# A change to a kernel

A Trainium2 kernel in raw Bass. Each change is traced through the code before it is run; then its result is given, and at the end why.

## The inputs

The reference program's inputs, by name, type and shape:

~~~text
L0_attn_hidden_states: float32 [16, 256, 128]
L0_attn_Wq: float32 [128, 128]
L0_attn_bq: float32 [128]
L0_attn_Wk: float32 [128, 128]
L0_attn_bk: float32 [128]
L0_attn_Wv: float32 [128, 128]
L0_attn_bv: float32 [128]
L0_attn_W1: float32 [128, 128]
L0_attn_b1: float32 [128]
L0_attn_W2: float32 [128, 16]
L0_attn_b2: float32 [16]
L0_ffn_router_w: float32 [32, 128]
L0_ffn_router_bias: float32 [32]
L0_ffn_gate_w: float32 [32, 128, 128]
L0_ffn_up_w: float32 [32, 128, 128]
L0_ffn_down_w: float32 [32, 128, 128]
L0_ffn_sgate_w: float32 [512, 128]
L0_ffn_sup_w: float32 [512, 128]
L0_ffn_sdown_w: float32 [128, 512]
L1_attn_ln1_g: float32 [128]
L1_attn_ln1_b: float32 [128]
L1_attn_ln2_g: float32 [128]
L1_attn_ln2_b: float32 [128]
L1_attn_time_decay: float32 [128]
L1_attn_time_first: float32 [128]
L1_attn_time_mix_k: float32 [128]
L1_attn_time_mix_v: float32 [128]
L1_attn_time_mix_r: float32 [128]
L1_attn_att_Wk: float32 [128, 128]
L1_attn_att_Wv: float32 [128, 128]
L1_attn_att_Wr: float32 [128, 128]
L1_attn_att_Wo: float32 [128, 128]
L1_attn_cm_k: float32 [128]
L1_attn_cm_r: float32 [128]
L1_attn_ffn_Wk: float32 [512, 128]
L1_attn_ffn_Wr: float32 [128, 128]
L1_attn_ffn_Wv: float32 [128, 512]
L1_ffn_shared_w1: float32 [512, 128]
L1_ffn_shared_w2: float32 [128, 512]
L1_ffn_experts_w1: float32 [8, 512, 128]
L1_ffn_experts_w2: float32 [8, 128, 512]
L1_ffn_gate_w: float32 [8, 128]
~~~

## The kernel

This version passes the check below. Parts that the changes do not touch are left out, as marked.

~~~python
import itertools
from contextlib import ExitStack
import numpy as np
import concourse.bass as bass
from concourse import mybir
F32 = mybir.dt.float32
F32R = mybir.dt.float32r
BF16 = mybir.dt.bfloat16
I32 = mybir.dt.int32
ALU = mybir.AluOpType
ACT = mybir.ActivationFunctionType
AX = mybir.AxisListType
P = 128
NB, T = 16, 256
TILES = NB * T // P
GROUPS = 8
TPG = TILES // GROUPS
GW = TPG * P
BPG = GW // T
TPB = T // P
N = TILES * P
HEADS, HD = 16, 8
HR = 32
LO, HI = 16, 16
VC = 2 * HD + 2
PARTS = 3
HQ = 4
E0, K0, SH0 = 32, 4, 4
E1, K1, CH1 = 8, 2, 4
ROWS0 = -(-(K0 * TILES // 2 + E0 - 1) // TPG) * GW
ROWS1 = -(-(K1 * TILES // 2 + E1 - 1) // TPG) * GW
CH_RWKV = 4
RWKV_IN = ("ln1_g", "ln1_b", "ln2_g", "ln2_b", "time_decay", "time_first", "time_mix_k", "time_mix_v", "time_mix_r",
           "cm_k", "cm_r", "att_Wk", "att_Wv", "att_Wr", "att_Wo", "ffn_Wr")
LN_EPS = 1e-5
STD_EPS = 1e-6
ROOT_SEED = 1597463007.0
ROOT_STEPS = 3
FROM = 1
XPARTS = 4
NEVER = -1e38
OUTSIDE = -3e38
def at(tile, start, size=P):
    return tile[:, bass.ds(start, size)]
def pipelined(eng, n, step):
    assert n % 2 == 0
    step(0, 0)
    with eng.Fori(0, n // 2 - 1) as i2:
        step(i2 * 2 + 1, 1)
        step(i2 * 2 + 2, 0)
    step(n - 1, 1)
    step(n, 0)
def is_at(i, n):
    return isinstance(i, int) and i == n
def groups(eng, group):
    group(0, True)
    with eng.Fori(1, GROUPS) as g:
        group(g, False)
def together(*streams):
    streams = list(streams)
    while streams:
        for x in list(streams):
            if next(x, streams) is streams:
                streams.remove(x)
class Chain:
    def __init__(self, eng, sem, base=0):
        self.eng, self.sem, self.base, self.n = eng, sem, base, 0
    def mark(self, ins):
        self.n += 1
        ins.then_inc(self.sem, 1)
    def wait(self):
        self.eng.wait_ge(self.sem, FROM + self.base + self.n)
    def link(self, ins):
        self.mark(ins)
        self.wait()
def build(nc, a, out):
    top = ExitStack()
# ... lines 78 to 85 stand in the diff
                ready.append(nc.alloc_semaphore(f"ready_{next(serial)}"))
                engines[i % len(engines)].sem_inc(ready[-1], FROM)
            nc.all_engine_barrier()
        def semaphore(name):
# ... lines 90 to 105 stand in the diff
        ident = keep("ident", P)
        ones = keep("ones", P)
        stats = keep("stats", TILES * 6)
        mean = keep("mean", TILES)
        rstd = keep("rstd", TILES)
        spread = keep("spread", TILES)
        root_tmp = keep("root_tmp", 2 * TILES)
        g_stats, g_mv = keep("g_stats", TPG * 6), keep("g_mv", TPG * 2)
        g_rstd, g_var = (keep(n, TPG) for n in ("g_rstd", "g_var"))
        scale_y1, shift_y1, shift_x1 = (keep(n, TILES) for n in ("scale_y1", "shift_y1", "shift_x1"))
        rows_of0, weight0 = keep("rows_of0", TILES * K0, I32), keep("weight0", K0 * TILES)
        ys0 = nc.dram_tensor("e0_ys1", (ROWS0, P), F32, kind="Internal").ap()
        zeros = keep("zeros", P)
        sorted_rows = [[nc.dram_tensor(f"e{layer}_xs{i}", (n, P), F32, kind="Internal").ap() for i in range(2)]
                       for layer, n in enumerate((ROWS0, ROWS1))]
        rows_cleared = [nc.alloc_semaphore(f"e{layer}_rows_cleared") for layer in range(2)]
        def merge_stats(c, st, mean_, var_, tmp_, count):
            s = st.rearrange("p (t s) -> p t s", s=6)
            c.mark(nc.vector.tensor_tensor(mean_, s[:, :, 1], s[:, :, 4], ALU.add))
            c.link(nc.vector.tensor_tensor(tmp_, s[:, :, 1], s[:, :, 4], ALU.subtract))
            c.mark(nc.vector.tensor_scalar(mean_, mean_, 0.5, None, ALU.mult))
            c.link(nc.vector.tensor_tensor(tmp_, tmp_, tmp_, ALU.mult))
            c.mark(nc.vector.tensor_tensor(var_, s[:, :, 2], s[:, :, 5], ALU.add))
            c.link(nc.vector.tensor_scalar(tmp_, tmp_, count / 2, None, ALU.mult))
            c.link(nc.vector.tensor_tensor(var_, var_, tmp_, ALU.add))
        def merge_steps(c, st, mean_, var_, tmp_, count):
            s = st.rearrange("p (t s) -> p t s", s=6)
            c.mark(nc.vector.tensor_tensor(mean_, s[:, :, 1], s[:, :, 4], ALU.add))
            c.mark(nc.vector.tensor_tensor(tmp_, s[:, :, 1], s[:, :, 4], ALU.subtract))
            yield
            c.wait()
            c.mark(nc.vector.tensor_scalar(mean_, mean_, 0.5, None, ALU.mult))
            c.mark(nc.vector.tensor_tensor(tmp_, tmp_, tmp_, ALU.mult))
            c.mark(nc.vector.tensor_tensor(var_, s[:, :, 2], s[:, :, 5], ALU.add))
            yield
            c.wait()
            c.mark(nc.vector.tensor_scalar(tmp_, tmp_, count / 2, None, ALU.mult))
            yield
            c.wait()
            c.mark(nc.vector.tensor_tensor(var_, var_, tmp_, ALU.add))
            yield
            c.wait()
        def inverse_root_steps(c, y, v, tmp):
            c.mark(nc.vector.tensor_scalar(y.bitcast(I32), v.bitcast(I32), -0.5, ROOT_SEED, ALU.mult, ALU.add))
            yield
            for _ in range(ROOT_STEPS):
                c.wait()
                c.mark(nc.vector.tensor_tensor(tmp, y, y, ALU.mult))
                yield
                c.wait()
                c.mark(nc.vector.scalar_tensor_tensor(tmp, tmp, -0.5, v, ALU.mult, ALU.mult))
                yield
                c.wait()
                c.mark(nc.vector.scalar_tensor_tensor(y, tmp, 1.5, y, ALU.add, ALU.mult))
                yield
            c.wait()
        def inverse_root(c, y, v, tmp):
            for _ in inverse_root_steps(c, y, v, tmp):
                pass
        def merged_root(c, st, mean_, rstd_, tmp_):
            merge_stats(c, st, mean_, rstd_, tmp_, P // 2)
            c.link(nc.vector.tensor_scalar(tmp_, rstd_, 1.0 / P, LN_EPS, ALU.mult, ALU.add))
            inverse_root(c, rstd_, tmp_, root_tmp[:, 0:rstd_.shape[1]])
        def group_root_steps(c, st, mv, rstd_, var_, tmp):
            for t in range(TPG):
                c.mark(nc.vector.bn_aggr(mv[:, 2 * t:2 * t + 2], st[:, t * 6:t * 6 + 6]))
            yield
            c.wait()
            c.mark(nc.vector.tensor_scalar(var_[:, :], mv[:, :].rearrange("p (t s) -> p t s", s=2)[:, :, 1], LN_EPS, None,
                                           ALU.add))
            yield
            c.wait()
            yield from inverse_root_steps(c, rstd_[:, :], var_[:, :], tmp)
        def group_stats(c, src, st):
            for t in range(TPG):
                c.mark(nc.vector.bn_stats(st[:, t * 6:t * 6 + 6], src[:, t * P:(t + 1) * P]))
        def group_root(c, src, st, mv, rstd_, var_):
            group_stats(c, src, st)
            c.wait()
            for _ in group_root_steps(c, st, mv, rstd_, var_, root_tmp[:, 0:TPG]):
                pass
        def residual_norm(dve, c, g, y, normed):
            group_root(c, y, g_stats, g_mv, g_rstd, g_var)
            for t in range(TPG):
                cols = slice(t * P, (t + 1) * P)
                last = nc.vector.tensor_scalar(y[:, cols], y[:, cols], g_mv[:, 2 * t:2 * t + 1], g_rstd[:, t:t + 1],
                                               ALU.subtract, ALU.mult)
            last.then_inc(normed, 1)
        def residual_add(pool, g, normed, added):
            pool.wait_ge(normed, FROM + g + 1)
            nc.gpsimd.tensor_tensor(at(x_tok, g * GW, GW), at(x_tok, g * GW, GW),
                                    at(y_tok, g * GW, GW), ALU.add).then_inc(added, 1)
        def transposes(pe, src, banks, ready, done, evacuated, which):
            for g in which:
                pe.wait_ge(ready, FROM + g + 1)
                if g >= 2:
                    pe.wait_ge(evacuated, FROM + g - 1)
                for t in range(TPG):
                    o = (g * TPG + t) * P
                    last = nc.tensor.transpose(banks[g % 2][:, t * P:(t + 1) * P], src[:, o:o + P], ident[:, :])
                last.then_inc(done, 1)
        with ExitStack() as s:
            x_loaded = [semaphore("x_loaded") for _ in range(XPARTS)]
            made = semaphore("constants_made")
            with nc.Block() as block:
                @block.sync
                def _(sp):
                    per = NB // XPARTS
                    for i in range(XPARTS):
                        sp.dma_start(x_tok[:, i * per * T:(i + 1) * per * T].rearrange("p (b u c) -> p b u c", u=TPB, c=P),
                                     a["x"][i * per:(i + 1) * per].rearrange("b (u p) c -> p b u c", p=P)).then_inc(
                                         x_loaded[i], 16)
                @block.vector
                def _(dve):
                    nc.vector.memset(ones[:, :], 1.0)
                    nc.vector.memset(zeros[:, :], 0.0)
                @block.gpsimd
                def _(pool):
                    nc.gpsimd.memset(ident[:, :], 0.0).then_inc(made, 1)
                    pool.wait_ge(made, FROM + 1)
# ... lines 226 to 238 stand in the diff
    ident, ones = env["ident"], env["ones"]
    phase = ExitStack()
    with phase:
        def sb(name, cols, dt=F32, rows=P):
            return phase.enter_context(nc.sbuf_tensor(name, [rows, cols], dt))
        PR = 2 * HR
        proj = {"q": sb("proj_q", N, rows=PR), "k": sb("proj_k", N, rows=PR)}
        pstat = {w: sb(f"pstat_{w}", NB * 6, rows=PR) for w in "qk"}
        pmean = {w: sb(f"pmean_{w}", NB, rows=PR) for w in "qk"}
        pvar = {w: sb(f"pvar_{w}", NB, rows=PR) for w in "qk"}
        ptmp = sb("ptmp", NB, rows=PR)
        v_tok = sb("v_tok", N)
        q_parts = sb("q_parts", N, F32R)
        pick = sb("pick", HEADS * P, F32R)
        pick_made, rows_cleared = env["plain_semaphore"]("pick_made"), env["plain_semaphore"]("rows_cleared")
        with ExitStack() as s:
            def tb(name, cols, dt=F32, rows=P):
                return s.enter_context(nc.sbuf_tensor(name, [rows, cols], dt))
            sem = lambda n: env["semaphore"](n)
            ps = [s.enter_context(nc.psum_tensor(f"ps{i}", [P, GW], F32)) for i in range(8)]
            w = {n: tb(f"w_{n}", P) for n in ("Wv", "W1")}
            w_qk = tb("w_qk", 2 * P)
            b_qk = tb("b_qk", 2 * P)
            w2 = tb("w2", PR)
            b = {n: tb(f"b_{n}", 1) for n in ("bv", "b1")}
            b2 = tb("b2", 1, rows=PR)
            h_fm = tb("h_fm", N)
            qk_tok = tb("qk_tok", LO * 2 * P)
            rows_fm = {"q": h_tok, "k": y_tok}
            v_fm, v_cent = tb("v_fm", GW), tb("v_cent", GW)
            gelu = {x: tb(f"gelu_{x}", GW) for x in "qk"}
            part_weight = tb("part_weight", 1)
            vstat, vmean = tb("vstat", BPG * 6), tb("vmean", BPG)
            weights, cleared = sem("weights"), sem("w2_cleared")
            WLOADS = len(w) + len(b) + 4 + 4
            stats_done, self_done = sem("stats_done"), sem("dve_done")
            rows_ready, fm_ps, fm_sb = sem("rows_ready"), sem("fm_ps"), sem("fm_sb")
            v_ps, v_sb = sem("v_ps"), sem("v_sb")
            qk_ps, qk_sb, turned_ps, turned_sb = map(sem, ("qk_ps", "qk_sb", "turned_ps", "turned_sb"))
            up_ps = {x: sem(f"up_{x}_ps") for x in "qk"}
            up_sb = {x: sem(f"up_{x}_sb") for x in "qk"}
            pr_ps = {x: sem(f"pr_{x}_ps") for x in "qk"}
            pr_sb = {x: sem(f"pr_{x}_sb") for x in "qk"}
            pstats_done = sem("pstats_done")
            v_self, centred, vt_ps, vt_sb = sem("v_self"), sem("centred"), sem("vt_ps"), sem("vt_sb")
            NQ, GPH, HT = LO // 2, GROUPS // 2, TILES // 2
            NTURN = 2 * HEADS // TPG
            up = {"q": ps[3], "k": ps[4]}
            down = {"q": ps[5], "k": ps[6]}
            with nc.Block() as block:
                @block.sync
                def _(sp):
                    for n in w:
                        sp.dma_start(w[n][:, :], a[n]).then_inc(weights, 16)
                    for n in b:
                        sp.dma_start(b[n][:, :], a[n]).then_inc(weights, 16)
                    for i, n in enumerate("qk"):
                        sp.dma_start(w_qk[:, i * P:(i + 1) * P], a["W" + n]).then_inc(weights, 16)
                        sp.dma_start(b_qk[:, i * P:(i + 1) * P],
                                     a["b" + n].rearrange("c o -> o c").partition_broadcast(P)).then_inc(weights, 16)
                    sp.wait_ge(cleared, FROM + 4)
                    for r in range(2):
                        sp.dma_start(w2[:, r * HR:r * HR + HEADS], a["W2"]).then_inc(weights, 16)
                        sp.dma_start(b2[r * HR:r * HR + HEADS, :], a["b2"]).then_inc(weights, 16)
                    for rows, done in zip(env["sorted_rows"], env["rows_cleared"]):
                        for x in rows:
                            sp.dma_start(x.rearrange("(p n) c -> p n c", p=P),
                                         env["zeros"][:, :].unsqueeze(1).broadcast_to([P, x.shape[0] // P, P])).then_inc(
                                             done, 16)
                @block.gpsimd
                def _(pool):
                    nc.gpsimd.memset(w2[:, :], 0.0).then_inc(cleared, 1)
                    nc.gpsimd.memset(b2[:, :], 0.0).then_inc(cleared, 1)
                    pool.wait_ge(cleared, FROM + 2)
                    nc.gpsimd.memset(part_weight[0:P // 2, :], 1.0).then_inc(cleared, 1)
                    nc.gpsimd.memset(part_weight[P // 2:P, :], 0.5).then_inc(cleared, 1)
                @block.tensor
                def _(pe):
                    env["transposes"](pe, h_tok, ps[6:8], rows_ready, fm_ps, fm_sb, range(GPH))
                    pe.wait_ge(weights, FROM + WLOADS * 16)
# ... lines 319 to 369 left out
                def _(act):
# ... lines 371 to 405 left out
                def _(dve):
# ... lines 407 to 441 left out
                    for _ in row_roots(0):
# ... lines 443 to 452 left out
                    for n, _ in enumerate(row_roots(1)):
# ... lines 454 to 462 left out
                    def centre(g):
# ... lines 464 to 478 left out
                        dve.sem_inc(centred, 1)
# ... lines 480 to 497 left out
        with ExitStack() as s:
# ... lines 499 to 533 left out
            with nc.Block() as block:
                @block.vector
                def _(dve):
# ... lines 537 to 616 left out
                def _(act):
                    act.sem_inc(qk_sb, AHEAD)
# ... lines 619 to 663 left out
                def _(pool):
# ... lines 665 to 667 left out
                    pool.sem_inc(parted, AHEAD)
# ... lines 669 to 722 left out
                def _(pe):
                    pe.sem_inc(qk_ps, AHEAD)
# ... lines 725 to 799 left out
def routed(nc, a, env, layer):
    x_tok, y_tok, h_tok, ident = (env[n] for n in ("x_tok", "y_tok", "h_tok", "ident"))
    stats, mean, rstd, spread = (env[n] for n in ("stats", "mean", "rstd", "spread"))
    gated = layer == 0
    E, K, SH, WE = ((E0, K0, SH0, WE0), (E1, K1, CH1, WE1))[layer]
    pre = f"e{layer}_"
# ... lines 806 to 819 left out
    if gated:
        assert ROWS == ROWS0
        ys.append(env["ys0"])
    OVER = NP - 1 if gated else NP
    with ExitStack() as s:
# ... lines 825 to 889 left out
        h_ready, fm_ps, fm_sb, lo_sb, logit_ps, logit_sb = map(
            sem, ("h_ready", "fm_ps", "fm_sb", "lo_sb", "logit_ps", "logit_sb"))
        shifted, exped, mask_ready, counted, summed, ranked, placed, owner_ready, owner_ps = map(
            sem, ("shifted", "exped", "mask_ready", "counted", "summed", "ranked", "placed", "owner_ready", "owner_ps"))
        dve_own, gate_ps, up_ps, silu_ready, hidden_ready, sum_ps, sum_out = map(
            sem, ("dve_own", "gate_ps", "up_ps", "silu_ready", "hidden_ready", "sum_ps", "sum_out"))
        scattered = [plain(f"scattered{i}") for i in range(GROUPS)]
        loaded = [sem(f"loaded{i}") for i in range(XB)]
        stored = [sem(f"stored{i}") for i in range(YB)]
        gathered = [plain(f"gathered{i}") for i in range(GB)]
        x_ps, x_sb, first_ps, t_silu, t_hidden, h_ps, h_sb, y_ps, y_sb = map(
            sem, ("x_ps", "x_sb", "first_ps", "t_silu", "t_hidden", "h_ps", "h_sb", "y_ps", "y_sb"))
        combined, own = sem("combined"), sem("own")
        c_loaded = sem("c_loaded") if gated else None
        normed, x_ready = sem("normed"), sem("x_ready")
        x_stats_done = sem("x_stats_done") if gated else sem("out_stored")
        def tile(x, t):
            return x[:, t * P:(t + 1) * P]
        def group(x, g):
            return x[:, g * GW:(g + 1) * GW]
        with nc.Block() as block:
            @block.sync
            def _(sp):
                sp.dma_start(router[:, :], a["router" if gated else "gate_w1"]).then_inc(small, 16)
                if gated:
                    sp.dma_start(bias[:, :], a["router_bias"].partition_broadcast(P)).then_inc(small, 16)
                for i, (n, c) in enumerate(SPLIT):
                    sp.dma_start(w_stage[i][:, :], a[n]).then_inc(staged, 16)
                sp.dma_start(w_down[:, :], a["sdown0" if gated else "sw2"]).then_inc(big, 16)
                WC = E // 4 * WE
                for i in range(4):
                    sp.dma_start(w_all[:, i * WC:(i + 1) * WC],
                                 a["w0" if gated else "w1"][:, i * WC:(i + 1) * WC]).then_inc(big, 16)
                if gated:
                    for n in RWKV_IN:
                        sp.dma_start(env["c_in"][n][:, :], a[n]).then_inc(c_loaded, 16)
                sp.wait_ge(lo_made, FROM + len(SPLIT))
                for n in range(QUADS + LAG):
                    if n < QUADS:
                        part, q = divmod(n, JQ)
                        if q == 0:
                            for g in range(part * GPP, (part + 1) * GPP):
                                sp.wait_ge(scattered[g], 16 * TPG * K)
                        if n >= XB:
                            sp.wait_ge(x_ps, FROM + n - XB + 1)
                        sp.dma_start(x_rows[n % XB][:, :].rearrange("p (t c) -> p t c", c=P),
                                     xs[part][q * GW:(q + 1) * GW].rearrange("(t p) c -> p t c", p=P)).then_inc(
                                         loaded[n % XB], 16)
                    if n >= LAG:
                        m = n - LAG
                        sp.wait_ge(y_sb, FROM + m + 1)
                        sp.dma_start(ys[m // JQ][m % JQ * GW:(m % JQ + 1) * GW].rearrange("(t p) c -> p t c", p=P),
                                     y_rows[m % YB][:, :].rearrange("p (t c) -> p t c", c=P)).then_inc(stored[m % YB], 16)
                if not gated:
                    for g in range(GROUPS):
                        sp.wait_ge(x_ready, FROM + g + 1)
                        sp.dma_start(env["out"][g * BPG:(g + 1) * BPG].rearrange("b (u p) c -> p b u c", p=P),
                                     group(x_tok, g).rearrange("p (b u c) -> p b u c", u=TPB, c=P)).then_inc(
                                         x_stats_done, 16)
                    sp.wait_ge(x_stats_done, FROM + 16 * GROUPS)
                else:
                    for i in range(YB):
                        sp.wait_ge(stored[i], FROM + 16 * ((QUADS - 1 - i) // YB + 1))
                    sp.wait_ge(c_loaded, FROM + 16 * len(RWKV_IN))
            @block.gpsimd
            def _(pool):
                nc.gpsimd.memset(ones_bf[:, :], 1.0).then_inc(constants, 1)
                nc.gpsimd.memset(later[:, :], -1.0).then_inc(constants, 1)
                nc.gpsimd.memset(one_row[:, :], 1.0).then_inc(constants, 1)
                flow3 = flow[:, :].rearrange("p (e t) -> p e t", t=PT)
                nc.gpsimd.memset(flow3[:, :, 0:1], 0.0).then_inc(constants, 1)
                nc.gpsimd.memset(flow3[:, :, 1:PT], 1.0).then_inc(constants, 1)
                nc.gpsimd.iota(tile_start[:, 0:1], pattern=[[P * P, 1]], base=0, channel_multiplier=P,
                               allow_small_or_imprecise_dtypes=True).then_inc(constants, 1)
                pool.wait_ge(constants, FROM + 6)
                nc.gpsimd.affine_select(out=later[:, :], in_=later[:, :], compare_op=ALU.is_ge, fill=0.0, base=0,
                                        pattern=[[-1, P]], channel_multiplier=1).then_inc(constants, 1)
                for i, (n, c) in enumerate(SPLIT):
                    pool.wait_ge(staged, FROM + 16 * len(SPLIT))
                    nc.gpsimd.tensor_copy(w_hi[n][:, :], w_stage[i][:, :]).then_inc(hi_made, 1)
# ... lines 970 to 975 stand in the diff
                    for t in range(part * PT, (part + 1) * PT):
                        for k in range(K):
                            nc.gpsimd.indirect_dma_start(
                                out=xs[part], out_offset=bass.IndirectOffsetOnAxis(ap=rows_of[:, t * K + k:t * K + k + 1], axis=0),
                                in_=tile(h_tok, t), in_offset=None, bounds_check=ROWS - 1).then_inc(scattered[t // TPG], 16)
                        if (t + 1) * K % 8 == 0:
                            pool.wait_ge(scattered[t // TPG], 16 * K * (t % TPG + 1))
                for part in range(OVER):
                    last = (part + 1) * JQ
                    for i in range(YB):
                        pool.wait_ge(stored[i], FROM + 16 * ((last - 1 - i) // YB + 1))
                    for t in range(part * PT, (part + 1) * PT):
                        if t >= GB:
                            pool.wait_ge(combined, FROM + t - GB + 1)
                        for k in range(K):
                            nc.gpsimd.indirect_dma_start(
                                out=got[t % GB][:, k * P:(k + 1) * P], out_offset=None, in_=ys[part],
                                in_offset=bass.IndirectOffsetOnAxis(ap=rows_of[:, t * K + k:t * K + k + 1], axis=0),
                                bounds_check=ROWS - 1).then_inc(gathered[t % GB], 16)
                        g = t // TPG
                        if t % TPG == TPG - 1 and g % GPP:
                            env["residual_add"](pool, g - 1, normed, x_ready)
                    env["residual_add"](pool, (part + 1) * GPP - 1, normed, x_ready)
            @block.tensor
            def _(pe):
                def turn(g):
                    if g >= NORMED:
                        pe.wait_ge(h_ready, FROM + g + 1 - NORMED)
                    pe.wait_ge(fm_sb, FROM + g)
                    for t in range(TPG):
                        last = nc.tensor.transpose(ps_t[:, t * P:(t + 1) * P], tile(h_tok, g * TPG + t), ident[:, :])
                    last.then_inc(fm_ps, 1)
                def route(g):
                    if g == 0:
                        pe.wait_ge(small, FROM + (32 if gated else 16))
                    pe.wait_ge(fm_sb, FROM + g + 1)
                    i = g % GPP
                    if i == 0 and g:
                        pe.wait_ge(owner_ps, FROM + g // GPP)
                        pe.wait_ge(table_read, FROM + g // GPP)
                    for t in range(TPG):
                        last = nc.tensor.matmul(ps_l[:, (i * TPG + t) * E:(i * TPG + t + 1) * E],
                                                h_fm[g][:, t * P:(t + 1) * P], router[:, :], start=True, stop=True)
                    last.then_inc(logit_ps, 1)
                def totals(part):
                    if part == 0:
                        pe.wait_ge(constants, FROM + 7)
                    pe.wait_ge(mask_ready, FROM + part + 1)
                    nc.tensor.matmul(ps_count[:, 0:PE_COLS], ones_bf[:, :], M.rearrange("p t e -> p e t"),
                                     start=True, stop=True).then_inc(counted, 1)
                def ranks(part):
                    pe.wait_ge(summed, FROM + part + 1)
                    nc.tensor.matmul(ps_count[:, 0:PE_COLS], later[:, :], mask[:, :], start=True, stop=True).then_inc(ranked, 1)
                def owners(part):
                    pe.wait_ge(owner_ready, FROM + part + 1)
                    nc.tensor.matmul(ps_l[0:1, 0:P], owner[:, :], ident[:, :], start=True, stop=True).then_inc(owner_ps, 1)
                def products(dst, name, o, g):
                    wh, wl = w_hi[name][:, o:o + P], w_lo[name][:, o:o + P]
                    nc.tensor.matmul(dst, wl, h_hi[g][:, :], start=True, stop=False)
                    nc.tensor.matmul(dst, wh, h_lo[g][:, :], start=False, stop=False)
                    return nc.tensor.matmul(dst, wh, h_hi[g][:, :], start=False, stop=True)
                def shared_first(n):
                    g, i = divmod(n, SH)
                    if n == 0:
                        pe.wait_ge(lo_made, FROM + len(SPLIT))
                    if i == 0:
                        pe.wait_ge(lo_sb, FROM + g + 1)
                    pe.wait_ge(hidden_ready, FROM + max(n - 1, 0))
                    if gated:
                        products(ps_gu[n % 2][:, 0:GW], "sgate0", i * P, g).then_inc(gate_ps, 1)
                        products(ps_gu[n % 2][:, GW:2 * GW], "sup0", i * P, g).then_inc(up_ps, 1)
                    else:
                        products(ps_up[n % 2][:, :], "sw1", i * P, g).then_inc(up_ps, 1)
                def shared_second(n):
                    g, i = divmod(n, SH)
                    if n == 0:
                        pe.wait_ge(big, FROM + 16 * 5)
                    if i == 0:
                        pe.wait_ge(sum_out, FROM + max(g - len(ps_sum) + 1, 0))
                    pe.wait_ge(hidden_ready, FROM + n + 1)
# ... lines 1056 to 1099 left out
                cols = [[pe.alloc_register(f"{pre}col{i}_{t}") for t in range(TPG)] for i in range(3)]
# ... lines 1101 to 1190 left out
            def _(act):
# ... lines 1192 to 1301 left out
            def _(dve):
# ... lines 1303 to 1340 left out
                def choose(part):
# ... lines 1342 to 1359 left out
                    dve.sem_inc(mask_ready, 1)
# ... lines 1361 to 1368 left out
                def bases(part):
# ... lines 1370 to 1379 left out
                    dve.sem_inc(summed, 1)
                def place(part):
# ... lines 1382 to 1392 left out
                    dve.sem_inc(placed, 1)
                    c.link(nc.vector.tensor_reduce(owner[:, :], below[:, :], axis=AX.X, op=ALU.add))
                    c.link(nc.vector.tensor_scalar(owner[:, :], owner[:, :], float(E - 1), float(WE), ALU.min, ALU.mult))
                    dve.sem_inc(owner_ready, 1)
                def table(part):
                    dve.wait_ge(owner_ps, FROM + part + 1)
                    c.link(nc.vector.tensor_copy(tile_cols[:, part * JT:(part + 1) * JT], ps_l[0:1, 0:JT]))
                    dve.sem_inc(table_read, 1)
# ... lines 1401 to 1425 left out
                dve.sem_inc(y_scaled, 1)
# ... lines 1427 to 1432 left out
                for _ in choose(0):
# ... lines 1434 to 1455 left out
                if gated:
                    for n in range(SU):
# ... lines 1458 to 1460 left out
                        if n < 16:
                            next(second, None)
                        if n == AT_TOTALS - 1:
                            for _ in second:
# ... lines 1465 to 1472 left out
                else:
                    for g in range(1, GROUPS):
# ... lines 1475 to 1481 left out
                        if g == 4:
                            for _ in second:
# ... lines 1484 to 1532 left out
                for n in range(steps):
# ... lines 1534 to 1540 left out
                    if n % (1 if gated else 4) == 0:
                        next(weights, None)
# ... lines 1543 to 1552 left out
def rwkv(nc, a, env):
# ... lines 1554 to 1559 left out
    with ExitStack() as s:
# ... lines 1561 to 1624 left out
        with nc.Block() as block:
            @block.sync
            def _(sp):
# ... lines 1628 to 1631 left out
            def _(dve):
# ... lines 1633 to 1640 left out
                def row_scales(t0, t1):
# ... lines 1642 to 1655 left out
                    dve.sem_inc(scaled1, 1)
                for _ in row_scales(0, TILES // 2):
# ... lines 1658 to 1661 left out
                dve.sem_inc(rests_made, 1)
# ... lines 1663 to 1667 left out
                dve.sem_inc(weights_made, 1)
# ... lines 1669 to 1761 left out
                def gathered_in(j):
# ... lines 1763 to 1775 left out
                    dve.sem_inc(combined, TPG)
# ... lines 1777 to 1850 left out
            def _(act):
# ... lines 1852 to 1862 left out
                def shares(g, src, names_, ready, used):
                    act.wait_ge(ready, FROM + g + 1)
# ... lines 1865 to 1888 left out
                        else:
                            act.wait_ge(prod_ready, FROM + g)
                            nc.scalar.activation(gate[:, :], ps_f[j % 2][:, :], ACT.Tanh, scale=0.5).then_inc(f_sb, 1)
                        if i:
                            act.wait_ge(f_sb, FROM + j)
                            nc.scalar.activation(kk[i - 1][:, :], kk[i - 1][:, :], ACT.Square).then_inc(squared, 1)
                def exps(g):
                    act.wait_ge(gaps_made, FROM + g + 1)
                    e = ex[g % 2]
                    nc.scalar.activation(e[:, 0:GW], gaps[:, :], ACT.Relu, bias=turn_back[:, :])
                    nc.scalar.activation(e[:, GW:2 * GW], gaps[:, :], ACT.Relu, scale=-1.0)
                    nc.scalar.activation(e[:, 2 * GW:3 * GW], gaps[:, :], ACT.Relu, bias=turn_at[:, :], scale=-1.0)
                    nc.scalar.activation(e[:, 3 * GW:4 * GW], gaps[:, :], ACT.Relu).then_inc(widened, 1)
                    act.wait_ge(widened, FROM + g + 1)
                    nc.scalar.activation(e[:, :], e[:, :], ACT.Exp, scale=-1.0).then_inc(exped, 1)
                def rows_mid(g):
                    act.wait_ge(scaled2, FROM + g + 1)
                    for t in range(TPG):
                        last = nc.scalar.activation(tile(y_tok, g, t), tile(h_tok, g, t), ACT.Identity,
                                                    bias=shift2[:, t:t + 1], scale=g_rstd[:, t:t + 1])
                    last.then_inc(rows2, 1)
                def turned_mid(g):
                    act.wait_ge(fm2_ps, FROM + g + 1)
                    act.wait_ge(f_mixed, FROM + 2 * max(g - 1, 0))
                    nc.scalar.activation(b3(xc[g % 2][:, :], W1T)[:, :, 1:W1T], b3(ps_t[1][:, :]), ACT.Identity,
                                         bias=vec["ln2_b"][:, :], scale=vec["ln2_g"][:, :]).then_inc(xc_ready, 1)
                def front_norm_y(g):
                    act.wait_ge(front_scaled, FROM + 1)
                    for t in range(TPG):
                        last = nc.scalar.activation(tile(y_tok, g, t), tile(y_tok, g, t), ACT.Identity,
                                                    bias=col(shift_y1, g, t), scale=col(scale_y1, g, t))
                    last.then_inc(front_normed, 1)
                def front_norm_x(g):
                    act.wait_ge(front_ready, FROM + g // 2 + 1)
                    for t in range(TPG):
                        last = nc.scalar.activation(tile(h_tok, g, t), tile(x_tok, g, t), ACT.Identity,
                                                    bias=col(shift_x1, g, t), scale=col(x_rstd, g, t))
                    last.then_inc(front_rows, 1)
                def tail_normed(j):
                    g = GPP + j
                    act.wait_ge(t_scaled, FROM + j + 1)
                    for t in range(TPG):
                        last = nc.scalar.activation(tile(y_tok, g, t), tile(y_tok, g, t), ACT.Identity,
                                                    bias=t_shift[:, t:t + 1], scale=t_rstd[:, t:t + 1])
                    last.then_inc(t_normed, 1)
                rows_in(0)
                turned_in(0)
                act.wait_ge(rests_made, FROM + 1)
                for n in range(GROUPS + 2):
                    if n < GROUPS:
                        kvr_in(n)
                    if n + 1 < GROUPS:
                        rows_in(n + 1)
                    if 0 <= n - 1 < GPP:
                        tail_normed(n - 1)
                    if n + 1 < GROUPS:
                        turned_in(n + 1)
                    if n >= 2:
                        feed(n - 2)
                    if n < GROUPS:
                        exps(n)
                    if 0 <= n - 1 < GROUPS:
                        rows_mid(n - 1)
                        turned_mid(n - 1)
                        shares(n - 1, xc, FEEDS, xc_ready, f_mixed).then_inc(shared2, 1)
                    if n == GROUPS - 1:
                        for g in range(GPP - 1):
                            front_norm_y(g)
                    if n == GROUPS:
                        front_norm_y(GPP - 1)
                for g in range(2):
                    front_norm_x(g)
                act.wait_ge(front_rows, FROM + 2)
            @block.gpsimd
            def _(pool):
                for t in range(PT, TILES):
                    if t - PT >= GB:
                        pool.wait_ge(combined, FROM + ((t - PT - GB) // TPG + 1) * TPG)
                    for k in range(K0):
                        nc.gpsimd.indirect_dma_start(
# ... lines 1969 to 1974 stand in the diff
                    pe.wait_ge(ready, FROM + g + 1)
                    pe.wait_ge(read, FROM + g)
                    for t in range(TPG):
                        last = nc.tensor.transpose(bank_[:, t * P:(t + 1) * P], tile(src, g, t), ident[:, :])
                    last.then_inc(done, 1)
                def key_value_gate(g):
                    now, was = (b3(xa[g % 2][:, :], W1T)[:, :, i:i + T] for i in (1, 0))
                    pe.wait_ge(xa_ready, FROM + g + 1)
                    for i, n in enumerate(names):
                        j = 3 * g + i
                        pe.wait_ge(kvr_sb, FROM + max(j - 1, 0))
                        nc.tensor.matmul(ps_kvr[j % 2][:, :], now_W[n][:, :], now, start=True, stop=False)
                        nc.tensor.matmul(ps_kvr[j % 2][:, :], was_W[n][:, :], was, start=False,
                                         stop=True).then_inc(kvr_ps, 1)
                def attention_out(g):
                    pe.wait_ge(wkv_ready, FROM + g + 1)
                    pe.wait_ge(o_sb, FROM + g)
                    for t in range(TPG):
                        o = slice(t * P, (t + 1) * P)
                        last = nc.tensor.matmul(ps_o[:, o], wkv[g % 2][:, o], mats["att_Wo"][:, :], start=True, stop=True)
                    last.then_inc(o_ps, 1)
                def feed_in(g, chunks):
                    for i in chunks:
                        j = FJ * g + i
                        pe.wait_ge(f_mixed, FROM + 2 * g + (2 if i == CH_RWKV else 1))
                        pe.wait_ge(f_sb, FROM + max(j - 1, 0))
                        if i < CH_RWKV:
                            last = nc.tensor.matmul(ps_f[j % 2][:, :], mats["ffn_Wk"][:, i * P:(i + 1) * P], f_mix["k"][:, :],
                                                    start=True, stop=True)
                        else:
                            for t in range(TPG):
                                o = slice(t * P, (t + 1) * P)
                                last = nc.tensor.matmul(ps_f[j % 2][:, o], f_mix["r"][:, o], mats["ffn_Wr"][:, :],
                                                        start=True, stop=True)
                        last.then_inc(f_ps, 1)
                def feed_out(g):
                    pe.wait_ge(prod_ready, FROM + g)
                    for i in range(CH_RWKV):
                        pe.wait_ge(squared, FROM + CH_RWKV * g + i + 1)
                        for t in range(TPG):
                            o = slice(t * P, (t + 1) * P)
                            last = nc.tensor.matmul(ps_v[:, o], kk[i][:, o], mats["ffn_Wv"][:, i * P:(i + 1) * P],
                                                    start=(i == 0 and t == 0), stop=(i == CH_RWKV - 1),
                                                    skip_group_check=True)
                    last.then_inc(v_ps, 1)
                turn(y_tok, 0, rows1, ps_t[0], xa_ready, fm1_ps)
                pe.wait_ge(weights_made, FROM + 1)
                for n in range(GROUPS + 2):
                    if n < GROUPS:
                        key_value_gate(n)
                    if n + 1 < GROUPS:
                        turn(y_tok, n + 1, rows1, ps_t[0], xa_ready, fm1_ps)
                    if n == 2:
                        pe.wait_ge(loaded, FROM + 32)
                    if 0 <= n - 2 < GROUPS:
                        feed_in(n - 2, range(0, 3))
                    if 0 <= n - 1 < GROUPS:
                        attention_out(n - 1)
                    if 0 <= n - 2 < GROUPS:
                        feed_in(n - 2, range(3, FJ))
                        feed_out(n - 2)
                    if 0 <= n - 1 < GROUPS:
                        turn(y_tok, n - 1, rows2, ps_t[1], xc_ready, fm2_ps)
def laid_out(d):
    f = lambda n: np.asarray(d[n])
    c = np.ascontiguousarray
    w = {"x": f("L0_attn_hidden_states")}
    for n in ("Wq", "Wk", "Wv", "W1", "W2"):
        w[n] = f("L0_attn_" + n)
    for n in ("bq", "bk", "bv", "b1", "b2"):
        w[n] = f("L0_attn_" + n).reshape(-1, 1)
    w["router"] = f("L0_ffn_router_w").T
    w["router_bias"] = f("L0_ffn_router_bias").reshape(1, -1)
    gate, up, down = (f("L0_ffn_" + n).transpose(2, 0, 1) for n in ("gate_w", "up_w", "down_w"))
    w["w0"] = np.concatenate([gate, up, down], axis=2).reshape(P, -1)
    w["sgate0"] = f("L0_ffn_sgate_w").T
    w["sup0"] = f("L0_ffn_sup_w").T
    w["sdown0"] = f("L0_ffn_sdown_w").T.reshape(SH0, P, P).transpose(1, 0, 2).reshape(P, -1)
    for n in ("ln1_g", "ln1_b", "ln2_g", "ln2_b", "time_decay", "time_first", "time_mix_k", "time_mix_v",
              "time_mix_r", "cm_k", "cm_r"):
# ... lines 2055 to 2075 left out
~~~

## The check

Each version is built for the chip and then run in the instruction-level simulator with its race detector on. The run must end, and the outputs must be finite and agree with the reference within bounds. A version can fail by a data race, a semaphore race, a deadlock, NaN or inf, wrong values, a read of memory that it has not written, or a refusal by the build. The simulator fills memory that was never written with NaN and refuses most reads of bytes that still belong to an earlier tile. The race detector takes semaphore waits and drains, with what follows from them, as order. Queue order serves between TensorE's matmuls and transposes, except in the row-tile case below; on another engine it does not order a compute instruction's write after an earlier compute instruction's read, whatever the distance. It also counts as data races, when nothing orders them, two engines on one PSUM bank and 32-partition quadrant, reads included; two matmuls from different row tiles of one tiling mode into one bank and quadrant; and two Pool instructions in which different Q7 cores both read or both write the same 16 partitions, the cores being counted from each operand's start partition. A wait on an engine's compute instruction covers its earlier compute instructions. Most reads of SBUF or PSUM bytes last written under another tensor's name are refused, padding included.

## Change 1, to the kernel above

~~~diff
--- before.py
+++ after.py
@@ -78,8 +78,7 @@
     with top:
         def keep(name, cols, dt=F32, rows=P):
             return top.enter_context(nc.sbuf_tensor(name, [rows, cols], dt))
-        ready = []
-        taken = []
+        ready, taken, spent = [], [], []
         def ready_semaphores(n):
             engines = (nc.sync, nc.scalar, nc.vector, nc.gpsimd, nc.tensor)
             for i in range(n):
@@ -90,16 +89,18 @@
             taken.append(ready.pop())
             return taken[-1]
         def plain_semaphore(name):
-            taken.append(nc.alloc_semaphore(f"{name}_{next(serial)}"))
-            return taken[-1]
-        def clear_semaphores(n):
-            nc.clear_and_free_semaphores(taken + ready)
+            return nc.alloc_semaphore(f"{name}_{next(serial)}")
+        def phase_over():
+            ready.extend(spent)
+            spent[:] = taken
             taken.clear()
-            ready.clear()
-            nc.all_engine_barrier()
-            ready_semaphores(n)
+        def renew_semaphores(pool):
+            for x in spent:
+                pool.sem_clear(x)
+            for x in spent:
+                pool.sem_inc(x, FROM)
         serial = itertools.count()
-        ready_semaphores(100)
+        ready_semaphores(116)
         x_tok = keep("x_tok", N)
         y_tok = keep("y_tok", N)
         h_tok = keep("h_tok", N)
@@ -226,13 +227,13 @@
                     nc.gpsimd.affine_select(out=ident[:, :], in_=ident[:, :], compare_op=ALU.not_equal,
                                             fill=1.0, base=0, pattern=[[-1, P]], channel_multiplier=1)
         attention0(nc, a, locals())
-        clear_semaphores(100)
+        phase_over()
         with ExitStack() as c_weights:
             c_in = {n: c_weights.enter_context(nc.sbuf_tensor("c_" + n, [P, a[n].shape[1]], F32)) for n in RWKV_IN}
             routed(nc, a, locals(), 0)
-            clear_semaphores(90)
+            phase_over()
             rwkv(nc, a, locals())
-        clear_semaphores(100)
+        phase_over()
         routed(nc, a, locals(), 1)
 def attention0(nc, a, env):
     x_tok, y_tok, h_tok = env["x_tok"], env["y_tok"], env["h_tok"]
@@ -970,6 +971,8 @@
                     pool.wait_ge(hi_made, FROM + i + 1)
                     nc.gpsimd.tensor_tensor(w_lo[n][:, :], w_stage[i][:, :], w_hi[n][:, :].bitcast(F32),
                                             ALU.subtract).then_inc(lo_made, 1)
+                if gated:
+                    env["renew_semaphores"](pool)
                 pool.wait_ge(cleared, 16 * NP)
                 for part in range(NP):
                     pool.wait_ge(placed, FROM + part + 1)
@@ -1969,6 +1972,7 @@
                             out=got[t % GB][:, k * P:(k + 1) * P], out_offset=None, in_=env["ys0"],
                             in_offset=bass.IndirectOffsetOnAxis(ap=rows_of0[:, t * K0 + k:t * K0 + k + 1], axis=0),
                             bounds_check=ROWS0 - 1).then_inc(gathered[t % GB], 16)
+                env["renew_semaphores"](pool)
             @block.tensor
             def _(pe):
                 def turn(src, g, ready, bank_, read, done):
~~~

### Trace

1. The diff, hunk by hunk.
 - Hunk 1: `ready, taken, spent = [], [], []` adds a third list.
 - Hunk 2: `plain_semaphore` no longer enters its semaphore in `taken`. `clear_semaphores` (clear, free, barrier, reallocate) becomes `phase_over` (list moves only) and `renew_semaphores(pool)` (`sem_clear` on all of `spent`, then `sem_inc` by FROM). The pool of semaphores goes from 100 to 116.
 - Hunk 3: the three `clear_semaphores` calls become `phase_over()`.
 - Hunk 4: in `routed`, Pool renews under `if gated:` after the `lo_made` loop.
 - Hunk 5: in `rwkv`, Pool renews after its gathers.
 - No tensor, shape, PSUM bank or data address changes.

2. The lists, by hand. Let A be the semaphores taken by the constants block and attention, R0 those of routed layer 0, W those of rwkv, R1 those of routed layer 1.
 - Start: ready = 116, spent = [], taken grows to A.
 - First `phase_over`: `ready.extend(spent)` adds nothing, `spent[:] = taken` gives A, and taken is emptied. ready = 116 − A.
 - routed(0) takes R0 from semaphores never used; its Pool renews spent = A.
 - Second `phase_over`: ready = 116 − A − R0 + A = 116 − R0, spent = R0.
 - rwkv takes W; its Pool renews R0.
 - Third `phase_over`: ready = 116 − W, spent = W.
 - routed(1) takes R1. `if gated:` is false there, so W is not renewed, and no later phase needs it.
 Every semaphore returned to ready has first been renewed in the intervening phase. `spent[:] = taken` copies before `taken.clear()`, so the clear does not empty spent.

3. Does a renewal hit a semaphore that the current phase uses? The renewal loops run while the code is traced. In routed(0) spent is A, and R0 came out of `ready.pop()`, disjoint from A because A was not yet put back. In rwkv spent is R0, and W came from 116 − R0, which may contain renewed A but no R0. Disjoint in both cases.

4. Is each clear ordered after the old phase's waits and increments, now that `nc.all_engine_barrier()` is gone from the phase change? The question is whether leaving a `nc.Block()` synchronises the engines. The constants block writes `ident` on Pool with `affine_select` carrying no increment. Attention's TensorE reads `ident[:, :]` after `pe.wait_ge(ready, FROM + g + 1)` on `rows_ready`, and no `clear_semaphores` ever stood between those two blocks. `ones` and `zeros` are memset on VectorE unsignalled, and SP reads `zeros` in the next block after waiting only for `cleared`, which Pool raises. The checked base therefore relies on an all-engine order, with completion, at a block's edge. The same edge separates attention's last block from routed(0), and routed(0) from rwkv. The clears lie inside the later block, so earlier waits and engine increments precede them.

5. DMA increments are asynchronous, so could one land after its clear?
 - Attention: `weights` is waited to `FROM + WLOADS * 16` by TensorE. The zero-filling DMAs may outlive attention, but they raise `env["rows_cleared"]`, allocated directly by `nc.alloc_semaphore` and never in taken or spent.
 - routed(0): SP ends with waits on every `stored[i]` and on `c_loaded` at `FROM + 16 * len(RWKV_IN)`. `small` is waited to FROM + 32, `staged` to FROM + 16·len(SPLIT), `big` to FROM + 80.
 - `loaded[i]` and `x_loaded` have their consumers in omitted lines. The SP lines reuse an `x_rows` buffer only after `x_ps`, so each load whose buffer is reused has a consumer.
 The old code also cleared them at the phase end, before any later wait. Nothing visible leaves a DMA increment open.

6. Does the clear/increment pair leave the right value? All `sem_clear` stand first on the Pool queue, then all `sem_inc(x, FROM)`. These are sequencer operations of one engine. The PSUM page of the Trainium skill says that sequencer instructions run on the sequencer and wait only for earlier engine work to be dispatched. That caution concerns using an increment as a completion signal; here it signals no engine work. Each semaphore goes old value → 0 → 1. FROM = 1, the base that every `wait_ge(..., FROM + ...)` and `Chain.wait` assumes, and the value `ready_semaphores` gave.

7. Can a later phase's wait meet the renewed semaphore early? A is renewed in routed(0) and first usable in rwkv; R0 is renewed in rwkv and first usable in routed(1). A block edge lies between in both cases, so the clear and the +1 precede any new wait or increment. The remaining fresh semaphores were set before the first barrier.

8. Could Pool's added instructions block it? `sem_clear` and `sem_inc` do not wait. In routed(0) they sit between the `lo_made` increments and `pool.wait_ge(cleared, 16 * NP)`. The scatters start slightly later, but no other engine's progress feeds the renewal. In rwkv the call is indented level with `for t in range(PT, TILES):`, so it runs once, after the last gather. It is outside any Fori.

9. Plain semaphores are no longer cleared, so does a count carry over? `scattered`, `gathered` and `pick_made` are allocated anew per phase by `plain_semaphore`, named with `next(serial)`. Routed(1)'s `scattered[g]` is a new semaphore starting at 0, as the wait `16 * TPG * K` needs. `rows_cleared[layer]` is separate per layer: two DMAs of 16 each, matching `16 * NP` if NP is 2.

10. Do the semaphores fit? The skill states 256 per core. The named pool takes 116, `env["rows_cleared"]` 2, attention's plain ones 2, `scattered` 8 in each of two layers, plus GB gathers in each of three phases. That is 136 + 3·GB; GB = 8 gives 160. GB is in omitted lines, as are any the runtime or blocks reserve, but there is wide room under 256.

11. Can `ready.pop()` run dry? The needs are A + R0 ≤ 116, R0 + W ≤ 116, W + R1 ≤ 116. The printed attention names give 5 in the constants block and 26 in its first stack. The second stack is omitted. Routed(0) prints about 37 single names besides XB + YB and others in omitted lines; rwkv's printed names are in the thirties. Sums of about 100 to 115 are plausible, but the deciding lines are left out and no overflow follows from the printed ones.

12. Weighing. No fault follows from the printed lines. The riskiest new access is Pool's `sem_clear` in the following phase without the former explicit barrier. It is closed by the block-edge order that `ident`'s unsignalled write already needs, and by SP's closing waits on `stored` and `c_loaded`. The residual risk is a semaphore count too small in the omitted allocations, a build refusal, then an unseen DMA increment. The forecast is a pass.

Verdict before the run: it passes the check (chance of passing: 82 in 100).

### Result

The version passed the check. It also gave the right result on a Trainium2 chip.

## Why change 1 passed

A near version deadlocked:

~~~text
DeadlockException: Deadlock detected!
simulate(): machine quiescent with 17 timeline(s) still parked — deadlock:
  core 0 I-12334: parked on SemWait { wait: SyncWait { sync_type: semaphore, id: 160, ant_name: Some("ready_60"), wait_mode: sem_ge_imm, wait_value: Some(7), wait_reg: None }, receive_overhead_ns: 0 }
  core 0 I-12741: parked on Pool's wait for descriptor-ring space: semaphore 235 is at 128 and must reach 384, the software DGE's count for a DMA issued earlier. If it was cleared without a dma_reset, or decremented other than by inc_swdge_sem(mode="sub"), Pool hangs here on hardware too.
[cut]
~~~

From that version to this one:

~~~diff
--- before.py
+++ after.py
@@ -79,7 +79,5 @@
         def keep(name, cols, dt=F32, rows=P):
             return top.enter_context(nc.sbuf_tensor(name, [rows, cols], dt))
-        ready, ready_plain = [], []
-        taken, taken_plain = [], []
-        spent, spent_plain = [], []
+        ready, taken, spent = [], [], []
         def ready_semaphores(n):
             engines = (nc.sync, nc.scalar, nc.vector, nc.gpsimd, nc.tensor)
@@ -92,19 +90,16 @@
             return taken[-1]
         def plain_semaphore(name):
-            taken_plain.append(ready_plain.pop() if ready_plain else nc.alloc_semaphore(f"plain_{next(serial)}"))
-            return taken_plain[-1]
+            return nc.alloc_semaphore(f"{name}_{next(serial)}")
         def phase_over():
             ready.extend(spent)
-            ready_plain.extend(spent_plain)
-            spent[:], spent_plain[:] = taken, taken_plain
+            spent[:] = taken
             taken.clear()
-            taken_plain.clear()
         def renew_semaphores(pool):
-            for x in spent + spent_plain:
+            for x in spent:
                 pool.sem_clear(x)
             for x in spent:
                 pool.sem_inc(x, FROM)
         serial = itertools.count()
-        ready_semaphores(120)
+        ready_semaphores(116)
         x_tok = keep("x_tok", N)
         y_tok = keep("y_tok", N)
~~~

The place most easily broken is the clearing of semaphores while the kernel goes on. `renew_semaphores` clears only `spent`, the semaphores of the phase before, and they return to `ready` only at the next `phase_over`, so no running phase waits on them. Each goes to 0 and then to `FROM`, the base that the waits on them add.

The near version also put plain semaphores into `spent_plain` and cleared them with `for x in spent + spent_plain:`. In `routed` the plain ones include `scattered` and `gathered`, which Pool's `indirect_dma_start` raises. Its message says Pool waits for descriptor-ring space on semaphore 235, which "is at 128 and must reach 384, the software DGE's count for a DMA issued earlier", and offers a clear without a `dma_reset` as a cause. So the rule comes from the message: a semaphore counted by the software DGE must not simply be cleared. Semaphore 235 is likely one of `scattered` or `gathered`; its name is not printed. The parked wait on `ready_60` is likely a consequence.

Here `plain_semaphore` is `return nc.alloc_semaphore(f"{name}_{next(serial)}")`: it enters no list, so no renewal touches it. Before the change, `clear_semaphores` used `nc.clear_and_free_semaphores(taken + ready)`, plain ones included, with a barrier; what that call does inside is not printed.

The trace in hindsight. Steps 2, 3 and 9 decided it: lists disjoint, and plain semaphores now new in each phase. Step 9 saw that they are no longer cleared but tested only whether a count carries over; it missed that the software DGE keeps its own count of them. Step 10 is unsupported in "GB gathers in each of three phases. That is 136 + 3·GB": 116 + 2 + 2 + 16 is 136, but in `rwkv` the allocation of `gathered` is not printed, so the third GB is a guess, as is GB = 8. Its "wide room under 256" is false if ids are handed out in order: the message gives `ready_60` the id 160, so the pool would begin at 100, and 136 semaphores would leave only 20 ids for the gathers and all else. Steps 5 and 11 rested on left-out lines; the pass settles that the 116 suffice and that no late increment is caught. Step 4 inferred order at a block's edge from unsignalled writes; the pass agrees with it.

To carry over. When a change clears or reuses semaphores in the middle of a kernel, check which of them Pool's DMAs raise, since the software DGE counts on them and a bare clear can leave Pool waiting for ring space.
